# A change to a kernel

A Trainium2 kernel in raw Bass. Each change is traced through the code before it is run; then its result is given, and at the end why.

## The inputs

From the reference program:

~~~python
kernel_name = 'mk_vit_tower_d1_tok_img768_r4_e944db'
~~~

The reference program's inputs, by name, type and shape:

~~~text
x: float32 [64, 4, 96, 96]
L0_tok_ln1_g: float32 [4096]
L0_tok_ln1_b: float32 [4096]
L0_tok_W_proj: float32 [4096, 192]
L0_tok_b_proj: float32 [192]
L0_tok_ln2_g: float32 [192]
L0_tok_ln2_b: float32 [192]
L0_attn_theta: float32 [96]
L0_attn_W_combine: float32 [192, 96]
L0_ffn_router_w: float32 [8, 192]
L0_ffn_Wg: float32 [8, 768, 192]
L0_ffn_Wu: float32 [8, 768, 192]
L0_ffn_Wd: float32 [8, 192, 768]
~~~

## The kernel

This version passes the check below. Parts that the changes do not touch are left out, as marked.

~~~python
import math
from contextlib import ExitStack
import concourse.bass as bass
from concourse import mybir
def vit_tower(nc, x, ln1_g, ln1_b, w_proj, b_proj, ln2_g, ln2_b, theta, w_comb, router,
              w_exp, out, slot_x):
    f32 = mybir.dt.float32
    f16 = mybir.dt.float16
    bf16 = mybir.dt.bfloat16
    i32 = mybir.dt.int32
    u32 = mybir.dt.uint32
    ALU = mybir.AluOpType
    ACT = mybir.ActivationFunctionType
    AX = mybir.AxisListType.X
    TILES, P, KT, TOKX = x.shape
    TOK = TOKX - 1
# ... lines 17 to 23 left out
    NTOK = out.shape[0] - SPARE
    LAST = NTOK - (TILES - 1) * TOK
    Q = theta.shape[0]
    HEADS = 12
    DK = Q // HEADS
    HB = 4
    HA = HEADS // HB
    DX = DK + 1
    E, _, EW = w_exp.shape
    HID = 768
    W2 = 2 * HID
    BLK = 256
    STEPS = HID // BLK
    HT = BLK // P
    CHUNK = P
    MORE = (2 * NTOK - 1) // CHUNK
    CHUNKS = E + MORE
    ROW = D + (P - D2) + 2
    NP = 8
    PW = EW // NP
    STAGES = 7
    GROUPS = [(0, 3), (3, 5)]
    GN = 3
    POOL_FIRST = 50
    VEC_TILES = (1, 2, 4)
    EPS = 1e-5
    BIG = 512.0
    MAGIC = 1.5 * 2.0 ** 23
    TURN = 2 * math.pi
    ROOT_SEED = float(0x5F1FFFF9)
    ROOT = ((0.703952253, 0.703952253 * 2.38924456), (0.50000016, 1.50000048))
    EARLY = 4
    YB = 4
    PB = 4
    VEC_PIECES = tuple(range(52, 64))
    VEC_STEPS = (3, 5, 6, 8, 9, 11, 12, 14, 15, 16, 17, 18)
    def on_pool(n):
        return n not in VEC_PIECES
    def splits_of(n, pool):
        return sum(on_pool(i) == pool for i in range(n + 1))
    def splits(n):
        return splits_of(n, on_pool(n))
    def spread(ap, dim, n):
        shape = list(ap.shape)
        shape[dim] = n
        return ap.broadcast_to(shape)
    ctx = ExitStack()
    with ctx:
        def sb(name, shape, dt=f32):
            return ctx.enter_context(nc.sbuf_tensor(name, shape, dt))
        def sem(name):
            return ctx.enter_context(nc.semaphore(name))
        experts = sb("experts", [P, E * EW])
        flat = experts[:, :]
        hi_w = flat.bitcast(f16)
        lo_w = flat.bitcast(bf16)
        at = EARLY * EW
        gw = flat[:, at:at + KT * (D + 1)].rearrange("p (k d) -> p k d", k=KT)
        at += KT * (D + 1)
# ... lines 83 to 95 left out
        diff = carve(P, i32)
# ... lines 97 to 111 left out
        ident = sb("ident", [P, P])
        ident_h = sb("ident_h", [P, P], f16)
        before = sb("before", [P, P], bf16)
# ... lines 115 to 144 left out
        QP = TILES * HEADS * 32
        QT = GN * HA * TOK
        XN = 2 * GN * TOK
        LATER = 4 * ROW + 3 * CHUNK + 6 * BLK + YB * D
        SHARED = max(QP + QT + XN, LATER)
        shared = sb("shared", [P, SHARED])
        qp = shared[:, 0:QP].rearrange("p (t h d) -> p t h d", t=TILES, h=HEADS)
        qT = shared[:, QP:QP + QT].rearrange("p (i a t) -> p i a t", i=GN, a=HA)
        xnT = shared[:, QP + QT:QP + QT + XN].rearrange("p (k t n) -> p k t n", k=2, t=GN)
        PRB = HB * HA * TOK
        probs = flat[:, (E - 1) * EW:(E - 1) * EW + 2 * PRB].rearrange("p (i b a t) -> p i b a t", i=2, b=HB, a=HA)
        blanks = flat[:, EARLY * EW - MORE * ROW:EARLY * EW].rearrange("p (k w) -> p k w", k=MORE)
        csum = h1[:, 0, :]
        c1_row = h1[ONE_Q:TOKX, 1, :]
        pick_one = yy[ONE_Q:TOKX, 0, 0, 0:TOK]
        pvT = sb("pvT", [P, 2, HA, TOK])
        rden = sb("rden", [P, HEADS])
        o = sb("o", [P, GN, Q])
        oT = sb("oT", [Q, GN, TOK])
        xs = sb("xs", [P, TILES, 2, ROW])
# ... lines 165 to 171 stand in the diff
        either = sb("either", [P, TILES + 1, E], bf16)
        place = sb("place", [P, TILES + 1, E])
        val = sb("val", [P, TILES, E])
        slot_val = sb("slot_val", [P, TILES, E])
        full = sb("full", [P, E])
        HALF = E // 2
        cum = sb("cum", [P, 2, HALF + E])
        base = sb("base", [P, E])
        posm = sb("posm", [P, 2, TILES, E])
        posf = sb("posf", [P, 2, TILES])
        posi = sb("posi", [P, 2, TILES], u32)
        cmp = sb("cmp", [P, MORE, E])
        cexp = sb("cexp", [P, MORE])
        word = sb("word", [P, 1])
        wordi = sb("wordi", [P, 1], i32)
        wboth = sb("wboth", [P, 3, TILES, E])
        meta = sb("meta", [P, TILES, E, 3], f16)
        slot_row = sb("slot_row", [P, E], u32)
        slot_w = sb("slot_w", [P, 2, E])
        at2 = 0
# ... lines 192 to 214 left out
        def picks(c):
            return picks3[:, c % PB] if c % PB < 3 else picks1
        BANK = 512
        ps = ctx.enter_context(nc.psum_tensor("ps", [P, 8 * BANK], f32))
# ... lines 219 to 226 left out
        def group_of(t):
            return 0 if t < GROUPS[0][1] else 1
        def logit_at(t):
            return (3 if t < GROUPS[0][1] else 5) * BANK + BANK - TILES * E + t * E
        def emb_at(t):
            g = group_of(t)
            return GROUP_AT[g] + (t - GROUPS[g][0]) * 256
        def ssq_at(t):
            return (7 if t < GROUPS[0][1] else 2) * BANK + 500 + t
# ... lines 236 to 254 left out
        pool_iota = sem("pool_iota")
# ... lines 256 to 271 left out
        cos_ready = sem("cos_ready")
        q_ready = sem("q_ready")
        qT_done = sem("qT_done")
        qT_ready = sem("qT_ready")
        scores_done = sem("scores_done")
        probs_ready = sem("probs_ready")
        pv_done = sem("pv_done")
        pvT_ready = sem("pvT_ready")
        back_done = sem("back_done")
        o_ready = sem("o_ready")
        oT_done = sem("oT_done")
        oT_ready = sem("oT_ready")
        proj_done = sem("proj_done")
        h1_kept = sem("h1_kept")
        xn_ready = sem("xn_ready")
        xs_ready = sem("xs_ready")
        parts_high = sem("parts_high")
        parts_ready = sem("parts_ready")
        picks_ready = sem("picks_ready")
# ... lines 291 to 297 stand in the diff
        either_ready = sem("either_ready")
        ranks_done = sem("ranks_done")
        place_ready = sem("place_ready")
        meta_ready = sem("meta_ready")
        meta_read = sem("meta_read")
        word_ready = sem("word_ready")
        scattered = sem("scattered")
        xc_in = [sem(f"xc_in{j}") for j in range(4)]
        xcT_done = sem("xcT_done")
        xh_ready = sem("xh_ready")
        xcT_ready = sem("xcT_ready")
        gu_done = sem("gu_done")
        act_ready = sem("act_ready")
        hid_ready = sem("hid_ready")
        hidT_done = sem("hidT_done")
        hh_ready = sem("hh_ready")
        hidT_ready = sem("hidT_ready")
        down_done = sem("down_done")
        y_ready = sem("y_ready")
# ... lines 317 to 322 left out
        NSTEP = CHUNKS * STEPS
# ... lines 324 to 345 left out
        def take_rest(eng, ops, n):
            e, j = divmod(n, NP)
            to = 2 * e * EW + j * PW
            eng.wait_ge(hi_done, n + 1)
            ops.tensor_tensor(lo_w[:, to + EW:to + EW + PW], stage[:, n % STAGES, :], hi_w[:, to:to + PW],
                              ALU.subtract).then_inc(split_pool if on_pool(n) else split_vec, 1)
        block = ctx.enter_context(nc.Block())
        @block.sync
        def _(sp):
            def load_pieces(n0, n1):
                for n in range(n0, n1):
                    e, j = divmod(n, NP)
# ... lines 358 to 378 left out
            sp.dma_start(slot_x[E * CHUNK:CHUNKS * CHUNK, :].rearrange("(p k) w -> p k w", k=MORE), blanks).then_inc(blank_out, 16)
            sp.dma_start(out[NTOK:NTOK + SPARE, :], blanks[0:SPARE, 0, 0:D]).then_inc(blank_out, 16)
            load_pieces(2 * STAGES + 2, 50)
            sp.wait_ge(h1_kept, len(GROUPS))
# ... lines 383 to 385 left out
            load_pieces(50, NP * E)
            sp.wait_ge(scattered, 16 * 2 * TILES)
            for c in range(E, CHUNKS):
# ... lines 389 to 392 left out
            for j in range(YB):
                sp.wait_ge(y_out[j], 16 * (CHUNKS // YB))
        @block.gpsimd
        def _(pool):
# ... lines 397 to 402 left out
            link(g.iota(diff[:, :], pattern=[[-1, P]], base=0, channel_multiplier=1))
# ... lines 404 to 407 left out
            g.iota(validi[:, :], pattern=[[TOK, TILES]], base=0, channel_multiplier=1).then_inc(pool_iota, 1)
# ... lines 409 to 432 left out
            def rests(n0, n1):
                for n in range(n0, n1):
                    if on_pool(n):
                        take_rest(pool, g, n)
            def low_parts(gr):
                t0, t1 = GROUPS[gr]
                pool.wait_ge(parts_high, gr + 1)
                g.tensor_tensor(parts[0:TOK, t0:t1, D:P + P], xs[0:TOK, t0:t1, 0, P:D], parts[0:TOK, t0:t1, P:D], ALU.subtract)
                g.tensor_tensor(parts[0:TOK, t0:t1, P + P:], xs[0:TOK, t0:t1, 0, 0:P], parts[0:TOK, t0:t1, 0:P],
                                ALU.subtract).then_inc(parts_ready, 1)
            square_adds(0)
            g.memset(blanks[:, :, :], 0.0)
            pool.wait_ge(pool_iota, 1)
            link(g.tensor_scalar(eighth[:, :], validi[:, 0:1], MORE / CHUNK, 0.5 * MORE / CHUNK - 0.5, ALU.mult, ALU.add))
            link(g.tensor_scalar(eighth[:, :], eighth[:, :], MAGIC, None, ALU.add))
            link(g.tensor_scalar(eighth[:, :], eighth[:, :], MAGIC, -float(CHUNK), ALU.subtract, ALU.mult))
            g.tensor_scalar(blanks[:, :, ROW - 2].bitcast(i32), spare_no[:, :], eighth[:, 0:1], None, ALU.add).then_inc(blank_ready, 1)
            rests(0, 9)
            square_adds(3)
# ... lines 452 to 462 stand in the diff
            pool.wait_ge(share_ready, 1)
            link(g.tensor_tensor(wsel[0:TOK, 1, :], wsel[0:TOK, 0, :], gexp[0:TOK, :], ALU.mult))
            for k in range(2):
                last = g.tensor_tensor(wboth[0:TOK, k], hot[0:TOK, k], spread(wsel[0:TOK, k, :].rearrange("p (t o) -> p t o", o=1), 2, E), ALU.mult)
            link(last)
            link(g.tensor_tensor(wboth[0:TOK, 2], wboth[0:TOK, 0], wboth[0:TOK, 1], ALU.add))
# ... lines 469 to 474 stand in the diff
            link(g.tensor_scalar(full[:, :], full[:, :], MAGIC, None, ALU.add))
            more, ends = cum[:, 0, HALF:], cum[:, 1, HALF:]
            link(g.tensor_scalar(base[:, :], full[:, :], MAGIC, 0.0, ALU.subtract, ALU.max))
            link(g.tensor_copy(more, base[:, :]))
            link(g.tensor_tensor(ends, more, cum[:, 0, HALF - 1:HALF - 1 + E], ALU.add))
            link(g.tensor_tensor(more, ends, cum[:, 1, HALF - 2:HALF - 2 + E], ALU.add))
            link(g.tensor_tensor(ends, more, cum[:, 0, HALF - 4:HALF - 4 + E], ALU.add))
            g.tensor_tensor(cmp[:, :, :], c_iota[:, :, :], spread(cum[:, 1:2, HALF:], 1, MORE), ALU.subtract)
            link(g.tensor_tensor(base[:, :], ends, base[:, :], ALU.subtract))
            g.tensor_scalar(cmp[:, :, :], cmp[:, :, :], 0.0, None, ALU.is_ge)
            link(g.tensor_scalar(base[:, :], base[:, :], float(CHUNK), None, ALU.mult))
            g.tensor_tensor(cmp[:, :, 0:4], cmp[:, :, 0:4], cmp[:, :, 4:8], ALU.add)
            link(g.tensor_tensor(base[:, :], base[:, :], away[:, :], ALU.add))
            g.tensor_tensor(cmp[:, :, 0:2], cmp[:, :, 0:2], cmp[:, :, 2:4], ALU.add)
            link(g.tensor_scalar(posm[0:TOK, 0], place[0:TOK, 0:TILES, :], float(CHUNK), None, ALU.is_ge))
            g.tensor_tensor(cexp[:, :], cmp[:, :, 0], cmp[:, :, 1], ALU.add)
            link(g.tensor_tensor(posm[0:TOK, 0], posm[0:TOK, 0], over(base[0:TOK, :]), ALU.mult))
            g.tensor_scalar(cexp[:, :], cexp[:, :], float(E - 1), None, ALU.min)
            link(g.tensor_tensor(posm[0:TOK, 1], place[0:TOK, 0:TILES, :], over(home[0:TOK, :]), ALU.add))
# ... lines 494 to 508 left out
            link(last)
            def scatter_rows(n0, n1):
                for n in range(n0, n1):
                    t, k = divmod(n, 2)
                    rows = TOK if t < TILES - 1 else LAST
                    pool.indirect_dma_start(
                        out=slot_x, out_offset=bass.IndirectOffsetOnAxis(ap=posi[0:rows, k, t:t + 1], axis=0),
                        in_=xs[0:rows, t, k, :], in_offset=None).then_inc(scattered, 16)
            def add_out(c):
                pool.wait_ge(y_ready, c + 1)
                if c < E:
                    rows = slot_row[:, c:c + 1]
                else:
                    wait_rows(pool, c)
                    rows = xc[:, (c - E) % 4, ROW - 2:ROW - 1].bitcast(u32)
                if c:
                    pool.wait_ge(y_out[(c - 1) % YB], 16 * ((c - 1) // YB + 1))
                pool.indirect_dma_start(
                    out=out, out_offset=bass.IndirectOffsetOnAxis(ap=rows, axis=0),
                    in_=yc[:, c % YB, :], in_offset=None, compute_op=ALU.add).then_inc(y_out[c % YB], 16)
            pool.wait_ge(blank_out, 32)
            pool.wait_ge(xs_ready, len(GROUPS))
            pool.wait_ge(out_base, 32)
            rests(POOL_FIRST, 52)
            scatter_rows(0, 5)
            add_out(0)
            scatter_rows(5, 10)
            for c in range(1, CHUNKS):
                add_out(c)
        @block.scalar
        def _(sc):
            a = nc.scalar
            def squares(t, j0, j1):
                for j in range(j0, j1):
                    wait_x(sc, t, j * GS // KC)
                    if j == 0 and t >= 2:
                        sc.wait_ge(ssq_done, t - 1)
                    if j > 2:
                        wait_added(sc, t, j - 2)
                    elif j > 0:
                        wait_added(sc, t - 1, j + NG - 3)
                    dst = ssq[:, t % 2] if j == 0 else sq[:, ((NG - 1) * t + j) % 2]
                    a.activation(dst, xbuf[:, t % 2, j * GS:(j + 1) * GS, 0:TOK], ACT.Square).then_inc(sq_ready, 1)
            def high_parts(n0, n1):
                for n in range(n0, n1):
                    e, j = divmod(n, NP)
                    to = 2 * e * EW + j * PW
                    if n == NP * 2:
                        sc.wait_ge(csum_ready, 1)
                    if n == NP * (EARLY - 1):
                        sc.wait_ge(blank_out, 32)
                    if n == NP * EARLY:
                        sc.wait_ge(tok_done, TILES)
                        sc.wait_ge(ssq_done, TILES)
                        sc.wait_ge(vec_consts, 1)
                    sc.wait_ge(stage_in[n % STAGES], 16 * (n // STAGES + 1))
                    a.copy(hi_w[:, to:to + PW], stage[:, n % STAGES, :]).then_inc(hi_done, 1)
            def load_x(t):
                sc.wait_ge(tok_done, t - 1)
                sc.wait_ge(sq_ready, NG * (t - 1))
                sc.dma_start(xbuf[:, t % 2], x[t]).then_inc(x_in[t % 2], 16)
            def cosine(n, dst, left, turned):
                sc.wait_ge(left_ready, n + 1)
                a.activation(turned, left, ACT.Abs).then_inc(abs_ready, 1)
                sc.wait_ge(abs_ready, n + 1)
                a.activation(dst, turned, ACT.Sin, bias=halfpi[0:TOK, 0:1], scale=-TURN).then_inc(cos_ready, 1)
            def cosine_of(gr):
                t0, t1 = GROUPS[gr]
                near = in_bank(gr, 0, Q, t1 - t0)
                cosine(gr + 1, near, in_bank(gr, Q, Q, t1 - t0), near)
            def turned(t):
                sc.wait_ge(qT_done, t + 1)
                if t >= GN:
                    sc.wait_ge(scores_done, t - GN + 1)
# ... lines 583 to 585 left out
            def attend(t):
                sc.wait_ge(scores_done, t + 1)
                if t >= 2:
                    sc.wait_ge(pv_done, t - 1)
                a.activation(probs[0:TOK, t % 2].rearrange("p b a t -> p b (a t)"),
                             ps[0:TOK, 3 * BANK:7 * BANK].rearrange("p (b n) -> p b n", b=HB)[:, :, 0:HA * TOK],
                             ACT.Exp, scale=DK ** -0.5).then_inc(probs_ready, 1)
            def weighed_out(t):
                sc.wait_ge(pv_done, t + 1)
                if t >= 2:
                    sc.wait_ge(back_done, t - 1)
                a.copy(pvT[:, t % 2], pcol(HOME[t], 0, HA * TOK).rearrange("p (a t) -> p a t", a=HA)).then_inc(pvT_ready, 1)
            def outputs(t):
                sc.wait_ge(oT_done, t + 1)
                if t >= GN:
                    sc.wait_ge(proj_done, 1)
                a.copy(oT[:, t % GN, :], pcol(HOME[t], 0, TOK, Q)).then_inc(oT_ready, 1)
            def keep_h1(g):
                t0, t1 = GROUPS[g]
                sc.wait_ge(xn_ready, g + 1)
                a.copy(h1[0:TOK, t0:t1, :], in_bank(g, 0, D, t1 - t0)).then_inc(h1_kept, 1)
            def rows(g):
                t0, t1 = GROUPS[g]
                n = t1 - t0
                sc.wait_ge(xn_ready, g + 1)
                sc.wait_ge(xnT_done, g + 1)
                if g:
                    sc.wait_ge(logits_done, g)
# ... lines 614 to 617 left out
            def choice_copy(i):
                g, part_n = divmod(i, 3)
                t0, t1 = GROUPS[g]
                if part_n == 0:
                    a.copy(xs[0:TOK, t0:t1, 1, 0:D], xs[0:TOK, t0:t1, 0, 0:D])
                else:
                    ins = a.copy(xs[0:TOK, t0:t1, 2 - part_n, D:ROW - 2], xs[0:TOK, t0:t1, 0, P:D])
                    if part_n == 2:
                        ins.then_inc(xs_ready, 1)
            sc.wait_ge(pool_consts, 1)
# ... lines 628 to 630 left out
            for j in range(NG):
                squares(1, j, j + 1)
                if 3 <= j <= 5:
                    high_parts(j - 3, j - 2)
            high_parts(3, 4)
            sc.wait_ge(tok_done, 2)
            a.copy(c1_row, ps[ONE_Q:TOKX, emb_at(0):emb_at(0) + D]).then_inc(c1_ready, 1)
            load_x(3)
            high_parts(4, 5)
            for j in range(NG):
                squares(2, j, j + 1)
                if j in (3, 6):
                    high_parts(4 + j // 3, 5 + j // 3)
            theta_angle = [ps[0:TOK, 4 * BANK + i * Q:4 * BANK + (i + 1) * Q] for i in range(2)]
            cosine(0, ctheta[0:TOK, :], theta_angle[1], theta_angle[0])
            high_parts(7, 10)
            for j in range(NG):
                squares(3, j, j + 1)
                if j >= 2:
                    high_parts(8 + j, 9 + j)
# ... lines 651 to 654 left out
            for j in range(3, NG):
                squares(4, j, j + 1)
                high_parts(13 + j, 14 + j)
            load_table(ACT.Exp)
            high_parts(21, 22)
# ... lines 660 to 662 left out
            high_parts(22, 24)
            attend(0)
            high_parts(24, 26)
            attend(1)
            weighed_out(0)
            high_parts(26, 27)
            attend(2)
            weighed_out(1)
            load_table(ACT.Sin)
            high_parts(27, 28)
            cosine_of(1)
            weighed_out(2)
            load_table(ACT.Exp)
            turned(3)
            turned(4)
            outputs(0)
            outputs(1)
            outputs(2)
            attend(3)
            high_parts(28, 30)
            attend(4)
            weighed_out(3)
            high_parts(30, 31)
            weighed_out(4)
            high_parts(31, 34)
            outputs(3)
            outputs(4)
            high_parts(34, 38)
            rows(0)
            keep_h1(0)
# ... lines 693 to 703 stand in the diff
                    sc.wait_ge(hid_ready, n - 1)
                a.activation(act[:, n % 2, :], pcol(n % 3, 0, BLK), ACT.Silu).then_inc(act_ready, 1)
            def hidden_high(n):
                sc.wait_ge(hidT_done, n + 1)
                a.copy(hh[:, n % 2], pcol(4 + n % 2, 0, BLK).rearrange("p (h t) -> p h t", h=HT)).then_inc(hh_ready, 1)
            def rows_high(c):
                sc.wait_ge(xcT_done, c + 1)
                a.copy(x1h[:, c % 2], pcol(7, 0, 2 * CHUNK).rearrange("p (k t) -> p k t", k=2)).then_inc(xh_ready, 1)
                if c < E:
                    a.copy(x1l[:, c % 2, :], pcol(7, 2 * CHUNK, CHUNK)).then_inc(xcT_ready, 1)
            def finish(c):
                sc.wait_ge(down_done, c + 1)
                if c < E:
                    sc.wait_ge(meta_read, c + 1)
                    w = slot_w[:, 0, c:c + 1]
                else:
                    wait_rows(sc, c)
                    w = xc[:, (c - E) % 4, ROW - 1:ROW]
                if c >= YB:
# ... lines 723 to 729 stand in the diff
                if n >= 1:
                    hidden_high(n - 1)
                if r == 1 and c + 1 < CHUNKS:
# ... lines 733 to 741 stand in the diff
            finish(CHUNKS - 1)
        @block.vector
        def _(dve):
            v = nc.vector
            steps = [0]
            def link(ins):
                steps[0] += 1
                ins.then_inc(vchain, 1)
                dve.wait_ge(vchain, steps[0])
            def rests(n0, n1):
                for n in range(n0, n1):
                    take_rest(dve, v, n)
            def mark(ins):
                steps[0] += 1
                ins.then_inc(vchain, 1)
            def root(g, step, unit=1.0):
                t0, t1 = GROUPS[g]
                n = t1 - t0
                vv, w = scratch(g, n), scratch(g, n, n)
# ... lines 761 to 768 left out
                    at = y if newton else rsi[0:TOK, t0:t1].bitcast(f32)
                    c, d = (k * unit if newton else k for k in ROOT[newton])
                    if part_n == 0:
                        mark(v.tensor_tensor(w, at, vv, ALU.mult))
                    elif part_n == 1:
                        mark(v.scalar_tensor_tensor(w, w, -c, at, ALU.mult, ALU.mult))
                    else:
                        mark(v.scalar_tensor_tensor(y, w, d, at, ALU.add, ALU.mult))
            def stats(g, src):
                t0, t1 = GROUPS[g]
                for t in range(t0, t1):
                    last = v.bn_stats(bns[0:TOK, t, :], src(t))
                link(last)
                for t in range(t0, t1):
                    last = v.bn_aggr(mv[0:TOK, t, :], bns[0:TOK, t, :])
                mark(last)
            def gains(j):
                dve.wait_ge(w_in[j], 16)
                ks = slice(j * KC, (j + 1) * KC)
# ... lines 788 to 816 stand in the diff
            v.tensor_tensor(e_valid[:, :, :], spread(e1[:, :].rearrange("p (o e) -> p o e", o=1), 1, TILES),
                            spread(valid[:, :].rearrange("p (t o) -> p t o", o=1), 2, E), ALU.mult)
            v.tensor_scalar(slot1[:, :], diff[:, :], -1.0, own1[:, :], ALU.mult, ALU.add).then_inc(vec_consts, 1)
            dve.wait_ge(vec_consts, 1)
            def bias_step(k):
                acc = pcol(6, k % 2 * D, D)
                if k < 2:
                    ins = v.tensor_scalar(acc, wraw[:, k, :], bcol[:, k:k + 1], None, ALU.mult)
                else:
                    dve.wait_ge(csum_step, k - 1)
                    ins = v.scalar_tensor_tensor(acc if k < KT - 1 else csum, wraw[:, k, :], bcol[:, k:k + 1], acc, ALU.mult, ALU.add)
                ins.then_inc(csum_step, 1)
            def halve(t):
                wait_added(dve, t, NG - 1)
                v.tensor_tensor(ssq[:, t % 2, 0:2], ssq[:, t % 2, 0:2], ssq[:, t % 2, 2:4], ALU.add).then_inc(ssq_halved, 1)
            def square_add(t, j):
                total = pcol(5, 0, GS * TOK).rearrange("p (k t) -> p k t", k=GS)
                acc = ssq[:, t % 2]
                term = sq[:, ((NG - 1) * t + j) % 2]
# ... lines 836 to 852 left out
            v.scalar_tensor_tensor(angle[1], whole[0:TOK, 0, :], -MAGIC, angle[0], ALU.add, ALU.subtract).then_inc(left_ready, 1)
# ... lines 854 to 858 left out
            def front(g):
                t0, t1 = GROUPS[g]
# ... lines 861 to 870 left out
                def centred(t):
                    return v.scalar_tensor_tensor(own(t), own(t), mv[0:TOK, t, 0:1], ln2g_b[0:TOK, :], ALU.subtract, ALU.mult)
# ... lines 873 to 876 left out
                mark(v.scalar_tensor_tensor(scratch(g, n), ps[0:TOK, ssq_at(t0):ssq_at(t0) + n], EPS, msq, ALU.add, ALU.subtract))
# ... lines 878 to 905 left out
                for t in range(t0, t1):
                    last = v.tensor_scalar(own(t, Q), h0[0:TOK, t, 0:Q], mv[0:TOK, t, 0:1], rs[0:TOK, t:t + 1], ALU.subtract, ALU.mult)
# ... lines 908 to 910 left out
                v.scalar_tensor_tensor(left, near, -MAGIC, turns, ALU.add, ALU.subtract).then_inc(left_ready, 1)
            def queries(g):
                t0, t1 = GROUPS[g]
# ... lines 914 to 929 left out
            def normed(g):
                t0, t1 = GROUPS[g]
# ... lines 932 to 939 left out
                for t in range(t0, t1):
                    last = v.tensor_scalar(xs[0:TOK, t, 0, 0:D], sums[:, t - t0, :], mv[0:TOK, t, 0:1], rs[0:TOK, t:t + 1],
                                           ALU.subtract, ALU.mult)
                last.then_inc(xn_ready, 1)
            def choose(g):
                t0, t1 = GROUPS[g]
                n = t1 - t0
                dve.wait_ge(logits_done, g + 1)
                link(v.tensor_copy(logit[0:TOK, t0:t1, :], ps[0:TOK, logit_at(t0):logit_at(t0) + n * E].rearrange("p (t e) -> p t e", e=E)))
                for t in range(t0, t1):
                    last = v.max(top[0:TOK, t, :], logit[0:TOK, t, :])
                link(last)
                for t in range(t0, t1):
                    last = v.max_index(topi[0:TOK, t, :], top[0:TOK, t, :], logit[0:TOK, t, :])
                link(last)
                choice = ps[0:TOK, 7 * BANK + 2 * t0:7 * BANK + 2 * t1].rearrange("p (t k) -> p t k", k=2)
                first = ps[0:TOK, 7 * BANK + 2 * TILES + t0 * E:7 * BANK + 2 * TILES + t1 * E].rearrange("p (t e) -> p t e", e=E)
                link(v.tensor_scalar(choice, topi[0:TOK, t0:t1, 0:2], 1.0, None, ALU.add))
                v.tensor_tensor(first, e_valid[0:TOK, t0:t1], spread(choice[:, :, 0:1], 2, E), ALU.is_equal)
# ... lines 959 to 967 stand in the diff
            queries(0)
            for j in range(3, NG):
                square_add(4, j)
            halve(4)
            front(1)
            weighed(0)
            queries(1)
            weighed(1)
            weighed(2)
            normed(0)
            weighed(3)
            weighed(4)
# ... lines 980 to 986 stand in the diff
                v.tensor_tensor(picks(c)[0:TOK], spread(slot1[0:TOK, :].rearrange("p (o c) -> p o c", o=1), 1, TILES),
                                spread(val_c, 2, CHUNK), ALU.is_equal).then_inc(picks_ready, 1)
            def shares():
                dve.wait_ge(gexp_ready, 1)
                link(v.tensor_scalar(wsel[0:TOK, 2, :], gexp[0:TOK, :], 1.0, None, ALU.add))
                v.reciprocal(wsel[0:TOK, 0, :], wsel[0:TOK, 2, :]).then_inc(share_ready, 1)
            dve.wait_ge(ranks_done, 1)
            te = TILES * E
            ranks = pcol(6, 0, te).rearrange("p (t e) -> p t e", e=E)
            chosen = ps[0:TOK, 6 * BANK + te + E:6 * BANK + 2 * te + E].rearrange("p (t e) -> p t e", e=E)
            dve.wait_ge(either_ready, len(GROUPS))
            link(v.scalar_tensor_tensor(chosen, ranks[0:TOK], 1.0, either[0:TOK, 0:TILES, :], ALU.add, ALU.mult))
            pick(0, chosen[:, :, 0:1])
# ... lines 1000 to 1007 stand in the diff
                    dve.wait_ge(hidT_done, n - 1)
                v.tensor_tensor(hid[:, n % 2, :], act[:, n % 2, :], pcol(n % 3, BLK, BLK), ALU.mult).then_inc(hid_ready, 1)
            def hidden_low(n):
                dve.wait_ge(hh_ready, n + 1)
                v.tensor_tensor(hl[:, n % 2], pcol(4 + n % 2, 0, BLK).rearrange("p (h t) -> p h t", h=HT), hh[:, n % 2],
                                ALU.subtract).then_inc(hidT_ready, 1)
            def rows_low(c):
                dve.wait_ge(xh_ready, c + 1)
                v.tensor_tensor(x1l[:, c % 2, :], pcol(7, 0, CHUNK), x1h[:, c % 2, 0, :], ALU.subtract)
                v.tensor_tensor(x1h[D2:P, c % 2, 1, :], ps[D2:P, 7 * BANK + CHUNK:7 * BANK + 2 * CHUNK], x1h[D2:P, c % 2, 1, :],
                                ALU.subtract).then_inc(xcT_ready, 1)
            def slot_facts(c):
                dve.wait_ge(xcT_done, c + 3)
                dve.wait_ge(xcT_ready, c + 3)
                facts = pcol(7, 3 * CHUNK, 3)
                v.tensor_scalar(slot_row[:, c:c + 1], facts[:, 0:1], spare_id[:, 0:1], None, ALU.add)
                link(v.tensor_copy(slot_w[:, 1, c:c + 1], facts[:, 1:2]))
                v.scalar_tensor_tensor(slot_w[:, 0, c:c + 1], facts[:, 2:3], 1.0 / 4096, slot_w[:, 1, c:c + 1], ALU.mult, ALU.add).then_inc(meta_read, 1)
            for n in range(NSTEP):
                c, r = divmod(n, STEPS)
                gate(n)
                if n >= 1:
# ... lines 1030 to 1036 stand in the diff
                if n in VEC_STEPS:
                    rests(52 + VEC_STEPS.index(n), 53 + VEC_STEPS.index(n))
            hidden_low(NSTEP - 1)
        @block.tensor
        def _(pe):
            mm = nc.tensor.matmul
            tr = nc.tensor.transpose
            def keep_busy(bank, n):
                for _ in range(n):
                    mm(pcol(bank, 0, BANK), before[:, :], spread(ones_b[:, :].rearrange("p (o c) -> p o c", o=1), 1, BANK // P),
                       start=True, stop=True)
            def keep_busy_by_fours(bank, n):
                for _ in range(n):
                    for b in range(HB):
                        r = slice(32 * b, 32 * b + 32)
                        mm(ps[r, bank * BANK:(bank + 1) * BANK], before[:, r],
                           spread(ones_b[:, :].rearrange("p (o c) -> p o c", o=1), 1, BANK // P), start=True, stop=True)
            def embed(t, k0, k1):
                m = TOKX if t == 0 else TOK
                dst = ps[0:m, emb_at(t):emb_at(t) + D + 1]
                for k in range(k0, k1):
                    if k % KC == 0 and (t == 0 or k == 0 or t == 1 and k == KT // 2):
                        wait_x(pe, t, k // KC)
                        if t == 0:
                            pe.wait_ge(gw_ready, k // KC + 1)
# ... lines 1062 to 1075 left out
            def turn_queries(t):
                pe.wait_ge(q_ready, group_of(t) + 1)
                for i in range(HA):
                    src = qp[0:TOK, t, i * HB:(i + 1) * HB].rearrange("p h d -> p (h d)")
                    last = tr(pcol(TURN_BANK[t], i * TOK, TOK), src, ident[0:TOK, 0:TOK])
# ... lines 1081 to 1108 left out
            def turn_back(t):
                pe.wait_ge(pvT_ready, t + 1)
                for i in range(HA):
                    last = tr(pcol(HOME[t], i * P, P, TOK), pvT[:, t % 2, i, :], ident[:, :])
                last.then_inc(back_done, 1)
            def turn_outputs(t):
                pe.wait_ge(o_ready, t + 1)
                tr(pcol(HOME[t], 0, TOK, Q), o[0:TOK, t % GN, :], ident[0:TOK, 0:TOK]).then_inc(oT_done, 1)
            def project(g):
                t0, t1 = GROUPS[g]
# ... lines 1119 to 1122 left out
            def turn_normed(g):
                t0, t1 = GROUPS[g]
                pe.wait_ge(xn_ready, g + 1)
                for i in range(t1 - t0):
                    tr(ps[0:P, XN_AT[g][0] + i * TOK:XN_AT[g][0] + (i + 1) * TOK], xs[0:TOK, t0 + i, 0, 0:P], ident[0:TOK, 0:TOK])
                    last = tr(ps[0:D2, XN_AT[g][1] + i * TOK:XN_AT[g][1] + (i + 1) * TOK], xs[0:TOK, t0 + i, 0, P:D], ident[0:TOK, 0:TOK])
                last.then_inc(xnT_done, 1)
            def route(g):
                t0, t1 = GROUPS[g]
# ... lines 1132 to 1201 left out
            pe.wait_ge(either_ready, len(GROUPS))
            mm(pcol(6, 0, (TILES + 1) * E), before[:, :], either[:, :, :].rearrange("p t e -> p (t e)"), start=True, stop=False)
            for t in range(TILES):
                last = mm(pcol(6, (t + 1) * E, (TILES - t) * E), ones_b[:, :], spread(either[:, t:t + 1, :], 1, TILES - t),
# ... lines 1206 to 1211 left out
            def turn_rows(c):
# ... lines 1213 to 1219 left out
                if c < E:
                    pe.wait_ge(picks_ready, c + 1)
                    pe.wait_ge(parts_ready, len(GROUPS))
# ... lines 1223 to 1228 left out
                else:
                    wait_rows(pe, c)
                    d = c - E
                    tr(pcol(7, 0, CHUNK), xc[:, d % 4, 0:P], ident[:, :])
                    tr(pcol(7, CHUNK, CHUNK), xc[:, d % 4, P:P + CHUNK], ident[:, :]).then_inc(xcT_done, 1)
# ... lines 1234 to 1247 left out
            def gate_up(n, off):
                c, r = divmod(n, STEPS)
                if n >= 3:
                    pe.wait_ge(hid_ready, n - 2)
                dst = pcol(n % 3, 0, 2 * BLK)
                k1, k2 = 2 * BLK * r, W2 + 2 * BLK * r
                mm(dst, x1h[:, c % 2, 0, :], part_w(0, off, k1, 2 * BLK), start=True, stop=False)
                mm(dst, x1h[:, c % 2, 0, :], part_w(1, off, k1, 2 * BLK), start=False, stop=False)
                mm(dst, x1l[:, c % 2, :], part_w(0, off, k1, 2 * BLK), start=False, stop=False)
                mm(dst, x1h[:, c % 2, 1, :], part_w(0, off, k2, 2 * BLK), start=False, stop=False)
                mm(dst, x1h[:, c % 2, 1, :], part_w(1, off, k2, 2 * BLK), start=False, stop=True).then_inc(gu_done, 1)
            def turn_hidden(n):
                pe.wait_ge(hid_ready, n + 1)
                if n >= 2:
                    pe.wait_ge(hidT_ready, n - 1)
                for h in range(HT):
                    last = tr(pcol(4 + n % 2, h * P, P), hid[:, n % 2, h * P:(h + 1) * P], ident[:, :])
                last.then_inc(hidT_done, 1)
            def down(n, off):
# ... lines 1267 to 1272 stand in the diff
                    k = r * HT + h
                    col = 2 * W2 + k * D
                    end = k == STEPS * HT - 1
                    mm(y, hh[:, n % 2, h, :], part_w(0, off, col, D), start=k == 0, stop=False)
                    mm(y, hh[:, n % 2, h, :], part_w(1, off, col, D), start=False, stop=False)
                    last = mm(y, hl[:, n % 2, h, :], part_w(0, off, col, D), start=False, stop=end)
                if r == STEPS - 1:
                    last.then_inc(down_done, 1)
            for n in range(NSTEP):
                c, r = divmod(n, STEPS)
                if r == 0:
                    if c < E:
                        wait_split(pe, NP * (c + 1) - 1)
                    if c == E:
                        pe.wait_ge(word_ready, 1)
                        pe.reg_mov(word_reg, pe.value_load(wordi[0:1, 0:1], min_val=0, max_val=TOP))
                    if c >= E:
                        w0 = pe.snap(word_reg, min_val=0, max_val=TOP)
                        pe.reg_mov(offs[c % 2], ((w0 >> (3 * (c - E))) & 7) * (2 * EW))
# ... lines 1292 to 1295 left out
                if r == 1 and c + 1 < CHUNKS:
                    turn_rows(c + 1)
                if n >= 2:
                    down(n - 2, offset((n - 2) // STEPS))
            down(NSTEP - 2, offset(CHUNKS - 1))
            turn_hidden(NSTEP - 1)
            down(NSTEP - 1, offset(CHUNKS - 1))
def kernel(x, L0_tok_ln1_g, L0_tok_ln1_b, L0_tok_W_proj, L0_tok_b_proj, L0_tok_ln2_g, L0_tok_ln2_b,
# ... lines 1304 to 1307 left out
    P, PATCH, SEQ, IMGS, TILES, BLK = 128, 32, 9, 13, 5, 256
# ... lines 1309 to 1313 left out
    TOK = IMGS * SEQ
# ... lines 1315 to 1319 left out
    E, HID, D = Wg.shape
# ... lines 1321 to 1342 left out
~~~

## The check

Each version is built for the chip and then run in the instruction-level simulator with its race detector on. The run must end, and the outputs must be finite and agree with the reference within bounds. A version can fail by a data race, a semaphore race, a deadlock, NaN or inf, wrong values, a read of memory that it has not written, or a refusal by the build. The simulator fills memory that was never written with NaN and refuses most reads of bytes that still belong to an earlier tile. The race detector takes semaphore waits and drains, with what follows from them, as order. Queue order serves between TensorE's matmuls and transposes, except in the row-tile case below; on another engine it does not order a compute instruction's write after an earlier compute instruction's read, whatever the distance. It also counts as data races, when nothing orders them, two engines on one PSUM bank and 32-partition quadrant, reads included; two matmuls from different row tiles of one tiling mode into one bank and quadrant; and two Pool instructions in which different Q7 cores both read or both write the same 16 partitions, the cores being counted from each operand's start partition. A wait on an engine's compute instruction covers its earlier compute instructions. Most reads of SBUF or PSUM bytes last written under another tensor's name are refused, padding included.

## Change 1, to the kernel above

~~~diff
--- before.py
+++ after.py
@@ -165,7 +165,6 @@
         top = sb("top", [P, TILES, 8])
         logit = sb("logit", [P, TILES, E])
         topi = sb("topi", [P, TILES, 8], u32)
-        gap = sb("gap", [P, TILES])
         gexp = sb("gexp", [P, TILES])
         wsel = sb("wsel", [P, 3, TILES])
         hot = sb("hot", [P, 2, TILES, E])
@@ -291,7 +290,6 @@
         xnT_done = sem("xnT_done")
         xnT_ready = sem("xnT_ready")
         logits_done = sem("logits_done")
-        gap_ready = sem("gap_ready")
         gexp_ready = sem("gexp_ready")
         hot_ready = sem("hot_ready")
         share_ready = sem("share_ready")
@@ -452,11 +450,11 @@
             for t in range(TILES):
                 for k in range(2):
                     g.iota(xs[:, t, k, ROW - 2:ROW - 1].bitcast(i32), pattern=[[0, 1]], base=t * TOK, channel_multiplier=1)
-            rests(9, 43)
+            rests(9, 36)
             low_parts(0)
-            rests(43, 45)
+            rests(36, 39)
             low_parts(1)
-            rests(45, POOL_FIRST)
+            rests(39, 43)
             pool.wait_ge(place_ready, 1)
             g.tensor_tensor(meta[0:TOK, :, :, 0], spread(row_no[0:TOK, :].rearrange("p (t o) -> p t o", o=1), 2, E),
                             place[0:TOK, 0:TILES, :], ALU.subtract)
@@ -469,6 +467,7 @@
             link(g.tensor_copy(meta[0:TOK, :, :, 1], wboth[0:TOK, 2]))
             link(g.tensor_tensor(wboth[0:TOK, 0], wboth[0:TOK, 2], meta[0:TOK, :, :, 1], ALU.subtract))
             g.tensor_scalar(meta[0:TOK, :, :, 2], wboth[0:TOK, 0], 4096.0, None, ALU.mult).then_inc(meta_ready, 1)
+            rests(43, POOL_FIRST)
             def over(w):
                 return spread(w.rearrange("p (o e) -> p o e", o=1), 1, TILES)
             link(g.tensor_scalar(full[:, :], place[:, TILES, :], 1.0 / CHUNK, -1.0 / CHUNK - 0.5 + 0.5 / CHUNK, ALU.mult, ALU.add))
@@ -693,11 +692,13 @@
             high_parts(38, 42)
             rows(1)
             keep_h1(1)
-            high_parts(42, 48)
-            sc.wait_ge(gap_ready, 1)
-            a.activation(gexp[0:TOK, :], gap[0:TOK, :], ACT.Exp).then_inc(gexp_ready, 1)
+            high_parts(42, 45)
+            sc.wait_ge(hot_ready, len(GROUPS))
+            for t in range(TILES):
+                last = a.activation(gexp[0:TOK, t:t + 1], top[0:TOK, t, 0:1], ACT.Exp, bias=top[0:TOK, t, 1:2], scale=-1.0)
+            last.then_inc(gexp_ready, 1)
             load_table(ACT.Silu)
-            high_parts(48, 50)
+            high_parts(45, 46)
             def silu(n):
                 sc.wait_ge(gu_done, n + 1)
                 if n >= 2:
@@ -723,7 +724,7 @@
                     sc.wait_ge(y_out[c % YB], 16 * (c // YB))
                 a.activation(yc[:, c % YB, :], pcol(Y_BANKS[c % 2], 0, D), ACT.Copy, scale=w).then_inc(y_ready, 1)
             rows_high(0)
-            high = 50
+            high = 46
             for n in range(NSTEP):
                 c, r = divmod(n, STEPS)
                 silu(n)
@@ -733,9 +734,9 @@
                     rows_high(c + 1)
                 if r == 2 and c:
                     finish(c - 1)
-                if n < 3 * len(GROUPS):
-                    choice_copy(n)
-                if n >= 2 and high < NP * E:
+                if 6 <= n < 6 + 3 * len(GROUPS):
+                    choice_copy(n - 6)
+                if n >= 1 and high < NP * E:
                     high_parts(high, high + 1)
                     high += 1
             hidden_high(NSTEP - 1)
@@ -788,29 +789,25 @@
                 v.tensor_tensor(gw[:, ks, 0:D], wraw[:, ks, :], spread(gcol[:, ks].rearrange("p (k o) -> p k o", o=1), 2, D),
                                 ALU.mult).then_inc(gw_ready, 1)
             v.memset(gw[:, :, D:D + 1], -1.0 / KD)
+            v.memset(either[:, :, :], 0.0)
+            dve.wait_ge(pool_iota, 1)
+            v.tensor_scalar(ident[:, :], diff[:, :], 0.0, None, ALU.is_equal)
             dve.wait_ge(gain_in, 16)
             gains(0)
-            v.memset(either[:, :, :], 0.0)
-            gains(1)
-            dve.wait_ge(pool_iota, 1)
-            v.tensor_scalar(ident[:, :], diff[:, :], 0.0, None, ALU.is_equal)
-            gains(2)
             v.tensor_scalar(before[:, :], diff[:, :], 0.0, None, ALU.is_lt)
-            gains(3)
             img = imgd[:, :, :].rearrange("p i r -> p (i r)")
             v.tensor_scalar(mask_f[:, 0, :], img, 0.0, None, ALU.is_equal)
             v.tensor_scalar(mask_f[:, 2, :], part[:, :], float(IMGS), -BIG, ALU.is_equal, ALU.mult)
-            gains(4)
             link(v.tensor_scalar(mask_f[:, 1, :], img, 0.0, BIG, ALU.is_equal, ALU.mult))
+            gains(1)
             v.scalar_tensor_tensor(mask[:, 0, :], part[:, :], float(IMGS), mask_f[:, 0, :], ALU.is_equal, ALU.add)
-            gains(5)
             v.tensor_tensor(mask[:, 1, :], mask_f[:, 2, :], mask_f[:, 1, :], ALU.add)
             v.tensor_scalar(pick_one, part[ONE_Q:TOKX, :], float(TOK - ONE_Q), None, ALU.is_equal)
-            gains(6)
+            for j in range(2, 8):
+                gains(j)
             v.tensor_scalar(own1[:, :], validi[:, 0:1], 1.0, None, ALU.add)
             v.tensor_scalar(spare_id[:, :], validi[:, 0:1], float(NTOK), None, ALU.add)
             v.tensor_scalar(row_no[:, :], validi[:, :], -float(NTOK), None, ALU.add)
-            gains(7)
             link(v.tensor_scalar(valid[:, :], validi[:, :], float(NTOK), None, ALU.is_lt))
             dve.wait_ge(pool_consts, 1)
             link(v.tensor_copy(e1[:, :], e1_i[:, :]))
@@ -959,9 +956,6 @@
                 link(v.tensor_tensor(hot[0:TOK, 1, t0:t1], e_valid[0:TOK, t0:t1], spread(choice[:, :, 1:2], 2, E), ALU.is_equal))
                 v.tensor_tensor(either[0:TOK, t0:t1, :], first, hot[0:TOK, 1, t0:t1], ALU.add).then_inc(either_ready, 1)
                 v.tensor_copy(hot[0:TOK, 0, t0:t1], first).then_inc(hot_ready, 1)
-            def gap_of_top():
-                dve.wait_ge(hot_ready, len(GROUPS))
-                v.tensor_tensor(gap[0:TOK, :], top[0:TOK, :, 1], top[0:TOK, :, 0], ALU.subtract).then_inc(gap_ready, 1)
             front(0)
             for j in range(1, 3):
                 square_add(4, j)
@@ -980,7 +974,6 @@
             normed(1)
             choose(0)
             choose(1)
-            gap_of_top()
             def pick(c, val_c):
                 if c >= PB:
                     dve.wait_ge(xcT_done, c - PB + 3)
@@ -1000,8 +993,9 @@
             shares()
             v.tensor_copy(place[:, :, :].rearrange("p t e -> p (t e)"), pcol(6, 0, te + E)).then_inc(place_ready, 1)
             v.tensor_copy(slot_val[0:TOK], chosen)
-            pick(1, chosen[:, :, 1:2])
-            dve.wait_ge(picks_ready, 2)
+            for c in range(1, PB):
+                pick(c, chosen[:, :, c:c + 1])
+            dve.wait_ge(picks_ready, PB)
             def gate(n):
                 dve.wait_ge(act_ready, n + 1)
                 if n >= 2:
@@ -1030,7 +1024,7 @@
                     hidden_low(n - 1)
                 if r == 1 and E <= c + 1 < CHUNKS:
                     rows_low(c + 1)
-                if r == 1 and c + 2 < E:
+                if r == 1 and PB <= c + 2 < E:
                     pick(c + 2, slot_val[0:TOK, :, c + 2:c + 3])
                 if r == 2 and 1 <= c <= E:
                     slot_facts(c - 1)
@@ -1267,6 +1261,8 @@
                 c, r = divmod(n, STEPS)
                 y = pcol(Y_BANKS[c % 2], 0, D)
                 pe.wait_ge(hidT_ready, n + 1)
+                if n == STEPS:
+                    pe.wait_ge(picks_ready, PB)
                 if r == 0 and c >= 2:
                     pe.wait_ge(y_ready, c - 1)
                 for h in range(HT):
~~~

### Trace

1. Hunks, in the diff's order.
- Buffer `gap` and semaphore `gap_ready` go.
- Pool: `rests` is split 9–36, 36–39, 39–43, and `rests(43, POOL_FIRST)` moves behind `meta_ready`.
- Scalar: pieces 42–45, a wait on `hot_ready`, five `Exp` activations with a [P,1] bias from `top` into `gexp`, then piece 45.
- Scalar loop: `high` starts at 46 instead of 50; one piece per step from n = 1 instead of n = 2; `choice_copy` moves from n = 0..5 to n = 6..11.
- Vector prologue: `ident`, `before`, masks and `gains(j)` are reordered.
- Vector: `gap_of_top` goes; picks 1..3 are made up front from `chosen` in PSUM bank 6; later picks start at c + 2 = PB.
- Tensor: `down` at n = 3 also waits `picks_ready` ≥ 4.

2. `gexp`. It was exp(top1 − top0) and is now exp(−1·top0 + bias) with bias = top1, the same value. The Trainium skill's ScalarE page gives `func(scale * in + bias)` with per-partition pointer operands, so the form is legal. `hot_ready` ≥ 2 comes from Vector instructions after both groups' linked `v.max`, so `top` is written. `last.then_inc(gexp_ready, 1)` covers the four earlier activations. No printed line uses `gap` any longer.

3. Waits lost with `gap_of_top`. Vector's own `hot_ready` wait leaves. `shares()` still waits `gexp_ready`, and Scalar raised that after `hot_ready` ≥ 2, so the order survives. `chosen` still has `dve.wait_ge(either_ready, len(GROUPS))`. Closed.

4. Vector prologue. `ident` and `before` read `diff`, after `dve.wait_ge(pool_iota, 1)`. `mask_f[:, 1]` is linked before both mask reads. `own1`, `spare_id` and `row_no` read `validi` after the same wait. `gains(0..7)` still runs in index order, so the `gw_ready` counts keep their meaning. Closed.

5. Picks up front. `chosen` lies in bank 6 with E = 8 ranks per tile, so columns 1..3 exist. `slot_val` columns were read for those picks before. Each pick raises `picks_ready`, reaching 4. Could PE overwrite bank 6 before picks 2 and 3 have read it? The new `pe.wait_ge(picks_ready, PB)` at n = 3 stands before chunk 1's `down`. `Y_BANKS` is in a left-out line, so which bank that protects is not decided here. No Vector step inside the loop is needed for `picks_ready` 4, so this wait cannot stall.

6. Pool before the loop, with STAGES = 7. It is taken that loading piece n needs the rest of piece n − 7, the reload wait being in a left-out line. `rests(9, 36)` needs `hi_done` 36, given by `high_parts(34, 38)` ahead of `rows(0)`. `high_parts(38, 42)` needs rests 31..34, done. `rests(36, 39)` needs 39, done there. `high_parts(42, 45)` needs rests 35..37, done before `low_parts(1)`. `rests(39, 43)` needs 43, given by that same call. Piece 45 needs rest 38. Nothing waits in a circle here, and `place_ready` depends on `gexp_ready`, which Scalar reaches. Closed.

7. `choice_copy` later. Pool waits `xs_ready` ≥ 2, now raised at Scalar n = 11. At that step the piece is 56, needing rest 49, which Pool does before its `xs_ready` wait. Piece 57 at n = 12 needs rest 50, after it. `finish(4)` at n = 17 needs `y_out[0]`, also after. In itself this placement makes no circle.

8. Now the pace of Scalar's pieces against Vector's consumption. On entry to the loop pieces 0..45 are done, `hi_done` = 46. `if n >= 1 and high < NP * E` with `high_parts(high, high + 1)` gives:
- n = 1: piece 46, `hi_done` 47
- n = 2: 47, count 48
- n = 3: 48, count 49
- n = 4: 49, count 50
- n = 5: 50, count 51
- n = 6: 51, count 52
- n = 7: 52, count 53

Before the change piece 50 fell at n = 2 and piece 52 at n = 4.

9. Who needs piece 52? `VEC_STEPS = (3, 5, 6, 8, ...)` is unchanged, and Vector at the end of its n = 3 runs `rests(52 + 0, 53 + 0)`. `take_rest` then does `eng.wait_ge(hi_done, n + 1)`, that is `hi_done` ≥ 53. So Vector stays at n = 3 until Scalar has finished n = 7's piece. Can Scalar reach n = 7 without Vector's n = 4?

10. Vector has issued gate(0)..gate(3), so `hid_ready` is at most 4. Scalar's `silu(n)` has `if n >= 2:` / `sc.wait_ge(hid_ready, n - 1)`. At n = 4 it needs 3 and at n = 5 it needs 4, so both can pass. At n = 6 it needs 5, which only gate(4) raises, and gate(4) is in Vector's n = 4, behind the blocked `rests`. Scalar therefore stops at the start of n = 6 with `hi_done` at most 51. Vector wants 53. `silu(6)` stands first in Scalar's step, ahead of its piece, so piece 51 is not done either.

11. Is there another source for either count? `hi_done` is incremented in `high_parts` on Scalar, whose calls are in one order on one queue. `hid_ready` is raised by `gate` on Vector. Neither queue goes past its wait, since each engine has its own in-order instruction stream. The old numbers support the reading: Vector's n = 3 waited for Scalar's n = 4, whose `silu(4)` needs `hid_ready` 3, already there.

12. Remaining places. Vector's next needs, pieces 53 at n = 5 and 54 at n = 6, would come at Scalar n = 8 and n = 9, with the same mismatch. `rests(43, 50)` on Pool needs `hi_done` 50, reached at Scalar n = 4, so Pool itself is not in the circle.

13. Weighing. The circle Vector `hi_done` ≥ 53 against Scalar `hid_ready` ≥ 5 is fixed by counts and holds on every schedule. No race was established ahead of it; the alias of the pick buffers and Y banks is unseen. The forecast is a deadlock between the Scalar and Vector engines in chunk 1 or at the start of chunk 2.

Verdict before the run: it deadlocks (chance of passing: 3 in 100).

### Result

The version deadlocked.

~~~text
DeadlockException: Deadlock detected!
simulate(): machine quiescent with 7 timeline(s) still parked — deadlock:
  Core 0: ACT waits for PE, PE waits for DVE, DVE waits for ACT.
  Core 0: ACT is stuck at I-986 (TensorCopy, kernel.py:709): hidT_done (Sem194) is 4 and must be >= 5. PE I-2802 (Matmult, kernel.py:1258) would add 1, but comes 2 instructions after I-2800, where PE is stuck; 43 more instructions would add to it.
  Core 0: PE is stuck at I-2800 (EventSemaphore, just before kernel.py:1258): hid_ready (Sem193) is 4 and must be >= 5. DVE I-1836 (TensorTensor, kernel.py:1003) would add 1, but comes 2 instructions after I-1833, where DVE is stuck; 43 more instructions would add to it.
  Core 0: DVE is stuck at I-1833 (TensorTensor, kernel.py:348): hi_done (Sem130) is 50 and must be >= 53. ACT I-991 (TensorCopy, kernel.py:564) would add 1, but comes 3 instructions after I-986, where ACT is stuck; 13 more instructions would add to it.
  Core 0: SP is stuck at I-193 (DMACopy, kernel.py:359): split_pool (Sem132) is 50 and must be >= 51. PL I-509 (TensorTensor, kernel.py:348) would add 1, but comes 1 instruction after I-508, where PL is stuck; 1 more instruction would add to it.
  Core 0: PL is stuck at I-508 (EventSemaphore, just before kernel.py:348): xs_ready (Sem167) is 0 and must be >= 2. ACT I-1019 (TensorCopy, kernel.py:623) would add 1, but comes 21 instructions after I-986, where ACT is stuck; 1 more instruction would add to it.
~~~

## Trying a fix

Steps 8 to 10 found it, but DVE's `hi_done` ≥ 53 meets ACT one wait earlier: `hidden_high(4)`, n = 5, with `hidT_done` 4 and PE's `hid_ready` 4. `VEC_STEPS` must follow Scalar's pieces: piece p comes at n = p − 45, so all early entries need moving.

~~~diff
--- before.py
+++ after.py
@@ -57,5 +57,5 @@
     PB = 4
     VEC_PIECES = tuple(range(52, 64))
-    VEC_STEPS = (3, 5, 6, 8, 9, 11, 12, 14, 15, 16, 17, 18)
+    VEC_STEPS = (7, 8, 9, 10, 11, 12, 13, 14, 15, 16, 17, 18)
     def on_pool(n):
         return n not in VEC_PIECES
~~~

Each Vector rest now sits in the step where Scalar makes its piece. Scalar's `finish` there needs `slot_facts`, which precedes `rests`, so no circle remains. Rest 55 falls at n = 10, before chunk 6 at n = 18; rest 63 at n = 18, before chunk 7 at n = 21. Reloads likely follow in time, piece 59 being due at n = 14. The remaining risk is a hidden race from the early picks or unseen buffer aliases. Chance of passing: 82 in 100.

The patched version passed the check.

The run confirms that moving `VEC_STEPS` ends the ring, and shows no second fault; the patched version was not run on a chip. It cures the fault and keeps the whole change; the early pieces' rests come later on Vector. "one wait earlier" is false: `finish(0)` and piece 50 lie between, so the stop is a step earlier. That reloads keep up was a guess, since the lines that order them are left out.

## Why change 1 failed

The deciding rule, from code and message: a wait must not need work that lies behind itself round the engines. Before the change piece 52 fell at Scalar n = 4, where `hidden_high(3)` needs nothing of Vector past `gate(3)`, already issued ahead of Vector's first `rests`. The waits are semaphore counts in each engine's own stream, so a chip would hang too (not run).

The trace in hindsight. Step 9, with the pace in step 8, decided it. Step 10 is false in "Scalar therefore stops at the start of n = 6": Scalar stops at n = 5 in `hidden_high(4)`. Step 13's "between the Scalar and Vector engines" leaves out TensorE, which carries the ring through `hidT_done`; the stop lies in chunk 1, as n = 5. Its "against Scalar `hid_ready` ≥ 5" is false too: Scalar never reached that wait, and TensorE is the engine parked on that count.

Step 6 rested on a guessed reload rule; SP's wait for `split_pool` ≥ 51 is consistent with it. Step 5 is false for pick 1 in "`slot_val` columns were read for those picks before": the removed line is `pick(1, chosen[:, :, 1:2])`, so only picks 2 and 3 read `slot_val`. Its bank doubt is not answered by the failing run, which stopped before chunk 1's `down`, but the patched version keeps these picks and the `picks_ready` wait unchanged and passes.

To carry over. When a producer's per-step schedule is shifted in a loop whose engines wait on each other, recompute for each fixed consumer step the producer step it needs, and check every wait of the producer up to there, through third engines too.
